# A change to a kernel

A Trainium2 kernel in raw Bass. Each change is traced through the code before it is run; then its result is given, and at the end why.

## The inputs

The reference program's inputs, by name, type and shape:

~~~text
x: float32 [6250, 128]
src: int32 [200000]
dst: int32 [200000]
edge_weight: float32 [200000]
L0_gnn_weight: float32 [3, 128, 128]
L0_gnn_w_ih: float32 [384, 128]
L0_gnn_w_hh: float32 [384, 128]
L0_gnn_b_ih: float32 [384]
L0_gnn_b_hh: float32 [384]
L1_gnn_W0: float32 [128, 128]
L1_gnn_b0: float32 [128]
L1_gnn_W1: float32 [128, 128]
L1_gnn_b1: float32 [128]
L1_gnn_W2: float32 [128, 128]
L1_gnn_b2: float32 [128]
~~~

## The kernel

This version passes the check below. Parts that the changes do not touch are left out, as marked.

~~~python
from contextlib import ExitStack
import concourse.bass as bass
from concourse import mybir
# ... lines 4 to 9 stand in the diff
N_NODES = 6250
N_EDGES = 200000
N_LAYERS = 3
# ... lines 13 to 20 left out
TILES = -(-N_NODES // P)
NODES = TILES * P
# ... lines 23 to 25 left out
GW = NODES // GROUPS
# ... lines 27 to 29 left out
SLABS = 7
SH = TILES // SLABS
ROW = TILES * SUB
# ... lines 33 to 42 stand in the diff
STRIPS_PER_GATHER = WIN * LANES // SUB
BATCHES_PER_GATHER = STRIPS_PER_GATHER * STRIP_BATCHES
EB = 125
BLOCKS = N_EDGES // EB
# ... lines 47 to 53 stand in the diff
        def sb(name, shape, dt=F32):
            return ctx.enter_context(nc.sbuf_tensor(name, shape, dt))
        def sem(name):
            return ctx.enter_context(nc.semaphore(name))
        adj_w = nc.dram_tensor("adj_w", [SIZE + P], F32).ap()
        adj_c = nc.dram_tensor("adj_c", [SIZE + P], F32).ap()
        adj_h = nc.dram_tensor("adj_h", [SIZE], F16).ap()
        def strip_rows(adj):
            return adj[0:SIZE].rearrange("(u p e) -> u p e", p=P, e=ROW)
# ... lines 63 to 69 stand in the diff
            return shared[:, NODES + i * GW:NODES + (i + 1) * GW]
        Y = sb("Y", [P, TILES, P])
        ring = sb("ring", [P, SLABS, PARTS, SH, SUB])
        ident = sb("ident", [P, P])
# ... lines 74 to 88 left out
        x_tops = sb("x_tops", [P, GROUPS])
        x_top = sb("x_top", [P, 1])
        bound = sb("bound", [P, 1])
# ... lines 92 to 108 stand in the diff
        dst_r = sb("dst_r", [EB, EB], I32)
        w_r = sb("w_r", [EB, EB])
        same = sb("same", [EB, EB])
        both = sb("both", [EB, EB])
        junk = sb("junk", [EB, EB])
        earlier = sb("earlier", [EB, EB])
        thresholds = sb("thresholds", [EB, STRIPS - 1])
        tjunk = sb("tjunk", [EB, STRIPS - 1])
        row_id = sb("row_id", [EB, 1])
        w_sum = sb("w_sum", [EB, 1])
        count = sb("count", [EB, 1])
        n_before = sb("n_before", [EB, 1])
        lo_i = sb("lo_i", [EB, 1], I32)
# ... lines 122 to 125 left out
        ps = ctx.enter_context(nc.psum_tensor("ps", [P, 8, 512], F32))
        s_const = sem("s_const")
# ... lines 128 to 137 left out
        s_setp = sem("s_setp")
# ... lines 139 to 161 left out
        s_yh = sem("s_yh")
        s_mark = sem("s_mark")
        s_tops = sem("s_tops")
        s_out = sem("s_out")
        s_first = sem("s_first")
# ... lines 167 to 174 stand in the diff
        s_colv = sem("s_colv")
        s_hot = sem("s_hot")
        s_hotw = sem("s_hotw")
        s_bmm = sem("s_bmm")
        s_bev = sem("s_bev")
# ... lines 180 to 182 left out
        s_mark_dve = sem("s_mark_dve")
        s_mark_pool = sem("s_mark_pool")
        s_mark_pe = sem("s_mark_pe")
# ... lines 186 to 198 stand in the diff
        SET0 = 1
        SET_ALL = SET0 + NC + 3 + 1
        ring_flat = ring[:, :, :, :, :].rearrange("p s u h c -> p (s u h c)")
        def prep(i, dt=F32, width=GATHERS * SLOTS):
            v = ring_flat[0:LANES, i * GATHERS * SLOTS:i * GATHERS * SLOTS + width]
            return v if dt == F32 else v.bitcast(dt)
        def by_window(v, width=SLOTS):
            return v.rearrange("p (g e) -> p g e", e=width)
        strip_w = ring_flat[:, 0:2 * ROW].rearrange("p (b h c) -> p b h c", b=2, h=TILES)
# ... lines 208 to 215 stand in the diff
        Y_low = y_flat[:, NODES // 2:NODES].bitcast(F16).rearrange("p (t f) -> p t f", f=P)
        out_buf = ring_flat[:, 0:NODES].rearrange("p (t f) -> p t f", f=P)
        def group(t, g):
            return t[:, bass.ds(g * GW, GW)]
        def tile_cols(t, n=1):
            return slice(t * P, (t + n) * P)
# ... lines 222 to 227 stand in the diff
            sp.dma_start(w_raw[:, 0:3, :], w_ih.rearrange("(c p) f -> p c f", p=P)).then_inc(s_in, 16)
            sp.dma_start(w_raw[:, 3:6, :], w_hh.rearrange("(c p) f -> p c f", p=P)).then_inc(s_in, 16)
# ... lines 230 to 241 stand in the diff
                with sp.Fori(0, GATHERS) as t:
                    for b in range(STRIPS_PER_GATHER):
                        u = STRIPS_PER_GATHER * t + b
                        sp.wait_ge(s_bev, 2 * BUFS + 2 * STRIP_BATCHES * (u + 1))
                        for adj, strip in ((adj_w, strip_w), (adj_h, strip_h)):
                            sp.dma_start(strip_rows(adj)[bass.ds(u, 1), :, :].rearrange("o p e -> (o p) e"),
                                         strip[:, b, :, :].rearrange("p h c -> p (h c)"))\
                              .then_inc(s_strip[b], 16)
                        sp.wait_ge(s_strip[b], 32 * (t + 1))
                        sp.sem_inc(s_sfree, 1)
            with sp.Else():
                sp.wait_ge(s_zfill, 1)
# ... lines 254 to 257 left out
                with sp.Fori(0, BLOCKS) as b:
                    edges = bass.ds(b * EB, EB)
                    sp.wait_ge(s_bv, START + BV * b)
                    cols = [(src_c, src), (dst_c, dst)]
                    for k, (t, a) in enumerate(cols):
                        sp.dma_start(t[:, :], a[edges].rearrange("(p o) -> p o", o=1)).then_inc(s_ld[k], 16)
# ... lines 264 to 266 left out
                sp.wait_ge(s_scattered, START + BLOCKS)
            sp.sem_inc(s_built, 1)
            def stream(adj, dest, first):
                with sp.Fori(0, N_LAYERS) as l:
                    with sp.Fori(0, GROUPS) as g:
                        n = (first + l) * GROUPS + g
                        for s in range(SLABS):
                            sp.wait_ge(s_used, SLABS * n + s + 1)
# ... lines 275 to 282 left out
            for j, (c, n) in enumerate(CHUNKS):
                sp.wait_ge(s_outa, j + 1)
# ... lines 285 to 287 left out
                else:
                    sp.dma_start(out[FULL * P:N_NODES, :], out_buf[0:TAIL, FULL, :]).then_inc(s_out, 16)
            sp.wait_ge(s_out, 16 * NC)
        @block.gpsimd
        def _(pool):
            pool.memset(ident[:, :], 0.0).then_inc(s_const, 1)
            pool.memset(earlier[:, :], 1.0).then_inc(s_const, 1)
            pool.wait_ge(s_const, 2)
            pool.affine_select(out=ident[:, :], in_=ident[:, :], compare_op=ALU.not_equal, fill=1.0,
                               base=0, pattern=[[-1, P]], channel_multiplier=1).then_inc(s_const, 1)
            pool.affine_select(out=earlier[:, :], in_=earlier[:, :], compare_op=ALU.is_gt, fill=0.0,
                               base=0, pattern=[[-1, EB]], channel_multiplier=1).then_inc(s_const, 1)
            pool.iota(thresholds[:, :], pattern=[[SUB, STRIPS - 1]], base=SUB, channel_multiplier=0,
                      allow_small_or_imprecise_dtypes=True).then_inc(s_const, 1)
            pool.iota(row_id[:, :], pattern=[[0, 1]], base=0, channel_multiplier=1,
                      allow_small_or_imprecise_dtypes=True).then_inc(s_const, 1)
            pool.memset(eps_t[:, :], EPS).then_inc(s_const, 1)
            pool.memset(averager[:, :], 1.0 / P).then_inc(s_const, 1)
            pool.memset(x_tops[:, :], NORM_BOUND).then_inc(s_const, 1)
            pool.iota(bases[:, :], pattern=[[WIN * LANES, GATHERS]], base=0, channel_multiplier=WIN,
# ... lines 308 to 341 stand in the diff
                    pool.wait_ge(s_bv, START + BV * (b + 1))
                    pool.sem_inc(s_mark_pool, 1)
                    for adj, val, s in ((adj_w, w_sum, s_scw), (adj_c, count, s_scc)):
                        pool.indirect_dma_start(out=adj.rearrange("(e o) -> e o", o=1),
                                                out_offset=bass.IndirectOffsetOnAxis(ap=cell[:, 0:1], axis=0),
                                                in_=val[:, :], in_offset=None, compute_op=ALU.add).then_inc(s, 16)
                    pool.wait_ge(s_scw, 16 * (b + 1))
                    pool.wait_ge(s_scc, 16 * (b + 1))
                    pool.sem_inc(s_scattered, 1)
        @block.tensor
        def _(pe):
            pe.sem_inc(s_used, SLABS)
            pe.sem_inc(s_evac, FREE)
            pe.sem_inc(s_gate, FREE)
            for s in (s_gv, s_rz, s_n, s_ye, s_bv, s_scattered):
                pe.sem_inc(s, START)
            pe.sem_inc(s_bmm, BUFS)
            pe.sem_inc(s_bev, 2 * BUFS)
            pe.sem_inc(s_sfree, AHEAD)
            pe.sem_inc(s_cent, AHEAD)
            pe.sem_inc(s_std, AHEAD)
            pe.wait_ge(s_const, N_CONST)
            pe.wait_ge(s_in, 16 * N_IN)
            for j, (c, n) in enumerate(CHUNKS):
                if j >= 2:
                    pe.wait_ge(s_setv, SET0 + j - 1)
                for k in range(n):
                    mm = pe.transpose(ps[:, 6 + j % 2, k * P:(k + 1) * P], Y[:, c + k, :], ident[:, :])
                mm.then_inc(s_setp, 1)
            for j in range(9):
                mm = pe.transpose(ps[:, j // 4, (j % 4) * P:(j % 4 + 1) * P], w_raw[:, j, :], ident[:, :])
            mm.then_inc(s_setp, 1)
            pe.wait_ge(s_setv, SET_ALL)
            def node_major(layer, w):
                for j, (c, n) in enumerate(CHUNKS):
                    pe.wait_ge(s_ye, START + NC * layer + max(j - 1, 0))
                    for k in range(n):
                        mm = pe.matmul(ps[:, 6 + j % 2, k * P:(k + 1) * P], xT[:, tile_cols(c + k)], w,
                                       start=True, stop=True)
                    mm.then_inc(s_yp, 1)
                pe.wait_ge(s_ye, START + NC * layer + NC)
                pe.sem_inc(s_mark_pe, 1)
            def aggregate(n, bank, last=True):
                pe.wait_ge(s_evac, n + 1)
                for s in range(SLABS):
                    pe.wait_ge(s_slab[s], 16 * (n + 1))
                    for k in range(SH):
                        h = s * SH + k
                        mm = pe.matmul(ps[:, bank, 0:GW], Y[:, h, :], ring[:, s, :, k, :],
                                       start=(h == 0), stop=(last and h == TILES - 1))
                    mm.then_inc(s_used, 1)
            def gates(n, par, g):
                xg = xT[:, bass.ds(g * GW, GW)]
                pe.wait_ge(s_evac, FREE + n + 1)
                pe.wait_ge(s_rz, START + 2 * n)
                pe.wait_ge(s_gv, START + GV * n)
                for bank, c in ((2, 0), (3, 1)):
                    pe.matmul(ps[:, bank, 0:GW], wT[:, c, :], aggS[par], start=True, stop=False)
# ... lines 400 to 433 stand in the diff
                n0 = l * GROUPS
                pe.wait_ge(s_gv, START + GV * n0)
                node_major(l, gw[:, bass.ds(l, 1), :].rearrange("p o f -> p (o f)"))
# ... lines 437 to 465 left out
            with pe.If(fits):
                with pe.Fori(0, N_LAYERS) as l:
# ... lines 468 to 473 left out
                    pe.transpose(ps[:, 3, 0:P], w_row[:, :], ident[:, :]).then_inc(s_bnd, 1)
                    pe.wait_ge(s_sc, SC * l + 9)
                    for j, (c, n) in enumerate(CHUNKS):
                        pe.wait_ge(s_ye, START + NC * layer + max(j - 3, 0))
                        for k in range(n):
                            mm = pe.matmul(ps[:, 4 + j % 4, k * P:(k + 1) * P], xT[:, tile_cols(c + k)], wcur[:, :],
                                           start=True, stop=True)
                        mm.then_inc(s_yp, 1)
                    pe.wait_ge(s_ye, START + NC * layer + NC)
                    pe.sem_inc(s_mark_pe, 1)
                    with pe.Fori(0, GROUPS // 2) as i:
                        for par in range(2):
                            n = n0 + 2 * i + par
                            pe.wait_ge(s_evac, n + 1)
                            for s in range(SLABS):
                                pe.wait_ge(s_slab[s], 16 * (n + 1))
                                for k in range(SH):
                                    for part in (Y_high, Y_low):
                                        mm = pe.matmul(ps[:, par, 0:GW], part[:, s * SH + k, :], ring_h[:, s, :, k, :],
                                                       start=(s == 0 and k == 0 and part is Y_high), stop=False)
                                mm.then_inc(s_used, 1)
# ... lines 495 to 510 left out
            for j, (c, n) in enumerate(CHUNKS):
# ... lines 512 to 514 left out
                for k in range(n):
                    mm = pe.transpose(ps[:, 4 + j % 4, k * P:(k + 1) * P], xT[:, tile_cols(c + k)], ident[:, :])
                mm.then_inc(s_outp, 1)
        @block.scalar
        def _(act):
# ... lines 520 to 523 left out
            for k, b in enumerate((b0, b1, b2)):
                act.dma_start(bg[:, k:k + 1], b.rearrange("(p o) -> p o", o=1)).then_inc(s_in, 16)
            def evac(n, par):
                act.wait_ge(s_used, SLABS * (n + 2))
                act.wait_ge(s_gate, n + 1)
                act.activation(aggS[par], ps[:, par, 0:GW], ACT.Copy).then_inc(s_evac, 1)
# ... lines 530 to 534 left out
                act.wait_ge(s_gv, START + GV * n + 2)
                act.activation(n_t, t_t, ACT.Tanh).then_inc(s_n, 1)
# ... lines 537 to 557 stand in the diff
                evac(n0, 0)
                with act.Fori(0, GROUPS // 2 - 1) as i:
# ... lines 560 to 567 left out
            def layer_norm(which):
                with act.Fori(0, GROUPS) as g:
                    act.wait_ge(s_cent, AHEAD + which * GROUPS + g + 1)
                    act.activation(group(y_flat, g), group(xT, g), ACT.Square).then_inc(s_sq, 1)
# ... lines 572 to 578 left out
            with act.Fori(0, GROUPS) as g:
                act.wait_ge(s_norm, g + 1)
                act.activation(group(resT, g), group(xT, g), ACT.Copy).then_inc(s_res, 1)
            with act.If(fits):
                with act.Fori(0, N_LAYERS) as l:
                    for j, (c, n) in enumerate(CHUNKS):
                        act.wait_ge(s_yp, NC * (N_LAYERS + l) + j + 1)
# ... lines 586 to 604 left out
            for j, (c, n) in enumerate(CHUNKS):
                act.wait_ge(s_outp, j + 1)
                act.activation(out_buf[:, c:c + n, :],
                               ps[:, 4 + j % 4, 0:n * P].rearrange("p (t f) -> p t f", f=P), ACT.Copy)\
                   .then_inc(s_outa, 1)
        @block.vector
        def _(dve):
            dve.memset(Y[:, FULL, :], 0.0).then_inc(s_setv, 1)
            for j, (c, n) in enumerate(CHUNKS):
                dve.wait_ge(s_setp, j + 1)
                dve.tensor_copy(xT[:, tile_cols(c, n)], ps[:, 6 + j % 2, 0:n * P]).then_inc(s_setv, 1)
            dve.wait_ge(s_setp, NC + 1)
            for j in range(3):
                n = min(4, 9 - 4 * j)
                dve.tensor_copy(wT[:, 4 * j:4 * j + n, :], ps[:, j, 0:n * P].rearrange("p (c f) -> p c f", f=P))\
                   .then_inc(s_setv, 1)
# ... lines 621 to 688 stand in the diff
                    for s in s_ld:
                        dve.wait_ge(s, 16 * (b + 1))
                    dve.wait_ge(s_scattered, START + b)
                    done = [0]
                    def step(ins):
                        done[0] += 1
                        ins.then_inc(s_bv, 1)
                        if done[0] < BV:
                            dve.wait_ge(s_bv, START + BV * b + done[0])
                    strip, major, minor, col, rep, keep, m1, m2 = (scal[:, i:i + 1] for i in range(8))
                    step(dve.tensor_scalar(same[:, :], src_r[:, :], src_c[:, 0:1], None, ALU.is_equal))
                    step(dve.scalar_tensor_tensor(out=both[:, :], in0=dst_r[:, :], scalar=dst_c[:, 0:1], in1=same[:, :],
                                                  op0=ALU.is_equal, op1=ALU.mult))
# ... lines 702 to 707 left out
                    step(dve.tensor_scalar(tjunk[:, :], thresholds[:, :], m1, 0.0, ALU.is_le, ALU.add,
                                           accum_out=strip))
# ... lines 710 to 723 left out
                    dve.sem_inc(s_mark_dve, 1)
# ... lines 725 to 729 left out
            def take_node_major(layer):
                for j, (c, n) in enumerate(CHUNKS):
                    dve.wait_ge(s_yp, NC * layer + j + 1)
                    dve.tensor_copy(Y[:, c:c + n, :], ps[:, 6 + j % 2, 0:n * P].rearrange("p (c f) -> p c f", f=P))\
                       .then_inc(s_ye, 1)
            with dve.Fori(0, N_LAYERS) as l:
                take_node_major(l)
                with dve.Fori(0, GROUPS) as g:
# ... lines 738 to 742 left out
                    dve.scalar_tensor_tensor(out=t_t, in0=ps[:, 5, 0:GW], scalar=bhh[:, 2:3], in1=r_t,
                                             op0=ALU.add, op1=ALU.mult).then_inc(s_gv, 1)
                    dve.wait_ge(s_gv, START + GV * n + 1)
                    dve.scalar_tensor_tensor(out=t_t, in0=ps[:, 4, 0:GW], scalar=bih[:, 2:3], in1=t_t,
                                             op0=ALU.add, op1=ALU.add).then_inc(s_gv, 1)
                    dve.wait_ge(s_n, START + n + 1)
                    dve.tensor_tensor(xg, xg, n_t, ALU.subtract).then_inc(s_gv, 1)
# ... lines 750 to 753 left out
                    dve.tensor_tensor(xg, xg, n_t, ALU.add).then_inc(s_gv, 1)
            def layer_norm(which):
                with dve.Fori(0, GROUPS) as g:
                    dve.tensor_tensor(group(xT, g), group(xT, g), group(resT, g), ALU.add).then_inc(s_sum, 1)
# ... lines 758 to 763 left out
                with dve.Fori(0, GROUPS) as g:
                    n = which * GROUPS + g
                    dve.wait_ge(s_std, AHEAD + n + 1)
                    dve.reciprocal(group(y_flat, g), group(y_flat, g)).then_inc(s_rec, 1)
                    dve.wait_ge(s_rec, n + 1)
                    dve.tensor_tensor(group(xT, g), group(xT, g), group(y_flat, g), ALU.mult).then_inc(s_norm, 1)
            dve.wait_ge(s_gv, START + GV * N_LAYERS * GROUPS)
            layer_norm(0)
            with dve.If(fits):
                with dve.Fori(0, N_LAYERS) as l:
# ... lines 774 to 776 left out
                    def sc_step(ins, wait=True):
                        scaled[0] += 1
                        ins.then_inc(s_sc, 1)
                        if wait:
                            dve.wait_ge(s_sc, SC * l + scaled[0])
                    def one(t):
# ... lines 783 to 794 left out
                    sc_step(dve.tensor_copy(bcur[:, :], bg[:, bass.ds(l, 1)]), wait=False)
                    assert scaled[0] == SC
                    for j, (c, n) in enumerate(CHUNKS):
                        dve.wait_ge(s_yh, NC * l + j + 1)
                        dve.tensor_tensor(Y_low[:, c:c + n, :],
                                          ps[:, 4 + j % 4, 0:n * P].rearrange("p (t f) -> p t f", f=P),
                                          Y_high[:, c:c + n, :], ALU.subtract).then_inc(s_ye, 1)
                    with dve.Fori(0, GROUPS) as g:
                        dve.wait_ge(s_evac, FREE + layer * GROUPS + g + 1)
                        dve.sem_inc(s_mark, 1)
                        dve.tensor_reduce(x_tops[:, bass.ds(g, 1)], group(xT, g), mybir.AxisListType.X, ALU.max)\
                           .then_inc(s_tops, 1)
                    dve.wait_ge(s_tops, (l + 1) * GROUPS)
            with dve.Else():
                with dve.Fori(0, N_LAYERS) as l:
                    dve.wait_ge(s_evac, FREE + (N_LAYERS + l) * GROUPS)
                    dve.tensor_copy(wcur[:, :], wT[:, bass.ds(6 + l, 1), :].rearrange("p o f -> p (o f)")).then_inc(s_cur, 1)
                    dve.tensor_copy(bcur[:, :], bg[:, bass.ds(l, 1)]).then_inc(s_cur, 1)
                    take_node_major(N_LAYERS + l)
# ... lines 814 to 820 stand in the diff
    import concourse.bacc as _bacc
# ... lines 822 to 827 stand in the diff
        arrays[f"in_{name}"] = a
        args.append(nc.dram_tensor(f"in_{name}", a.shape, _mybir.dt.from_np(a.dtype), kind="ExternalInput").ap())
    args.append(nc.dram_tensor("out_0", (N_NODES, P), _mybir.dt.float32, kind="ExternalOutput").ap())
    gnn_program(nc, *args)
    r = _run(nc, [arrays], core_ids=[0])
    return r.results[0]["out_0"]
~~~

## The check

Each version is built for the chip and then run in the instruction-level simulator with its race detector on. The run must end, and the outputs must be finite and agree with the reference within bounds. A version can fail by a data race, a semaphore race, a deadlock, NaN or inf, wrong values, a read of memory that it has not written, or a refusal by the build. The simulator fills memory that was never written with NaN and refuses most reads of bytes that still belong to an earlier tile.

## Change 1, to the kernel above

~~~diff
--- before.py
+++ after.py
@@ -4,6 +4,7 @@
 F32 = mybir.dt.float32
 I32 = mybir.dt.int32
 F16 = mybir.dt.float16
+BF16 = mybir.dt.bfloat16
 ALU = mybir.AluOpType
 ACT = mybir.ActivationFunctionType
 P = 128
@@ -33,10 +34,13 @@
 SIZE = STRIPS * P * ROW
 WIN = 2
 SLOTS = P
+SHARE = SLOTS // WIN
 LANES = 112
 GATHERS = NODES // WIN // LANES
 WINDOWS = GATHERS * LANES
-KEYS = WIN * TILES
+FOREIGN = P
+PREPS = 4
+PG = GATHERS // PREPS
 BATCH = 4
 BUFS = 4
 STRIP_BATCHES = SUB // WIN // BATCH
@@ -47,7 +51,7 @@
 CHUNK = 4
 CHUNKS = [(c, min(CHUNK, TILES - c)) for c in range(0, TILES, CHUNK)]
 NC = len(CHUNKS)
-def gnn_program(nc, x, src, dst, edge_weight, gnn_w, w_ih, w_hh, b_ih, b_hh,
+def gnn_program(nc, x, src, dst, firsts, edge_weight, gnn_w, w_ih, w_hh, b_ih, b_hh,
                 W0, b0, W1, b1, W2, b2, out):
     ctx = ExitStack()
     with ctx:
@@ -63,7 +67,7 @@
         def strips(adj):
             return adj[0:SIZE].rearrange("(u p h c) -> p u h c", p=P, h=TILES, c=SUB)
         xT = sb("xT", [P, NODES])
-        shared = sb("shared", [P, 3 * WINDOWS])
+        shared = sb("shared", [P, 3 * (WINDOWS + LANES)])
         columns = shared[:, :].rearrange("p (k w) -> p k w", k=3)
         resT = shared[:, 0:NODES]
         def gate_buffer(i):
@@ -92,17 +96,27 @@
         expo = sb("expo", [P, 1], I32)
         scale = sb("scale", [P, 1], I32)
         unscale = sb("unscale", [P, 1], I32)
-        firsts = nc.dram_tensor("firsts", [BLOCKS], I32).ap()
         bases = sb("bases", [LANES, GATHERS])
         n_blocks = sb("n_blocks", [LANES, GATHERS])
         in_block = sb("in_block", [LANES, GATHERS])
         block_i = sb("block_i", [LANES, GATHERS], I32)
-        start_i = sb("start_i", [LANES, GATHERS], I32)
-        covered = sb("covered", [LANES, 1])
+        starts = sb("starts", [LANES, GATHERS])
+        starts_i = sb("starts_i", [LANES, GATHERS], I32)
+        below = sb("below", [LANES, WIN + 1, GATHERS])
+        places = sb("places", [LANES, WIN, GATHERS])
+        degrees = sb("degrees", [LANES, WIN, GATHERS])
+        take = sb("take", [LANES, WIN, GATHERS + 2])
+        take_i = sb("take_i", [LANES, WIN, GATHERS + 2], I32)
+        take_now = sb("take_now", [LANES, WIN], I32)
+        slot_lo = sb("slot_lo", [LANES, WIN, GATHERS + 1])
+        slot_hi = sb("slot_hi", [LANES, WIN, GATHERS + 1])
+        disorder = sb("disorder", [LANES, PREPS])
+        covered = sb("covered", [LANES, 2])
+        slot_iota = sb("slot_iota", [LANES, SHARE])
         ones = sb("ones", [LANES, 1])
         flag = sb("flag", [1, 1], I32)
         iota_lo = sb("iota_lo", [P, P])
-        iota_key = sb("iota_key", [P, KEYS])
+        iota_key = sb("iota_key", [P, TILES])
         src_c = sb("src_c", [EB, 1], I32)
         dst_c = sb("dst_c", [EB, 1], I32)
         src_r = sb("src_r", [EB, EB], I32)
@@ -167,8 +181,10 @@
         s_pv = sem("s_pv")
         s_rows = sem("s_rows")
         s_wdst = sem("s_wdst")
+        s_take = sem("s_take")
         s_wsrc = sem("s_wsrc")
         s_wwgt = sem("s_wwgt")
+        s_key = sem("s_key")
         s_cov = sem("s_cov")
         s_flag = sem("s_flag")
         s_colp = sem("s_colp")
@@ -186,13 +202,21 @@
         GV = 5
         BV = 19
         N_IN = 17
-        N_CONST = 13
+        N_CONST = 17
         AHEAD = 2
-        PREP_CNT = 1 + GATHERS
-        PREP_START = PREP_CNT + 2 + 4
-        PREP_COVER = PREP_START + 4
-        PREP_ALL = PREP_COVER + 4
-        COL_BANKS = 3 * GATHERS // 4
+        KEY_STEPS = 7
+        QUARTER = BATCHES_PER_GATHER // 4
+        BLOCK_STEPS, START_STEPS, DEGREE_STEPS = PG + 2, 4, 9
+        order = [("block", 0)]
+        for c in range(1, PREPS):
+            order += [("block", c), ("start", c - 1)] + ([("degree", c - 2)] if c > 1 else [])
+        order += [("start", PREPS - 1), ("degree", PREPS - 2), ("degree", PREPS - 1)]
+        BLOCKS_READY, STARTS_READY, steps = {}, {}, 1
+        for kind, c in order:
+            steps += {"block": BLOCK_STEPS, "start": START_STEPS, "degree": DEGREE_STEPS}[kind]
+            if kind != "degree":
+                (BLOCKS_READY if kind == "block" else STARTS_READY)[c] = steps
+        PREP_ALL = steps + 9
         START = 1
         FREE = 2
         SC = 9
@@ -208,8 +232,21 @@
         strip_h = ring_flat[:, 2 * ROW:3 * ROW].bitcast(F16).rearrange("p (b h c) -> p b h c", b=2, h=TILES)
         y_flat = Y[:, :, :].rearrange("p t f -> p (t f)")
         hot_lo = y_flat[:, 0:BUFS * BATCH * P].rearrange("p (b w l) -> p b w l", b=BUFS, w=BATCH)
-        hot_key = y_flat[:, BUFS * BATCH * P:BUFS * BATCH * (P + 2 * KEYS)].rearrange(
-            "p (b w k x) -> p b w k x", b=BUFS, w=BATCH, k=2)
+        after_lo = BUFS * BATCH * P
+        hot_key = y_flat[:, after_lo:after_lo + BUFS * BATCH * TILES].rearrange("p (b w x) -> p b w x", b=BUFS, w=BATCH)
+        after_key = after_lo + BUFS * BATCH * TILES
+        hot_weight = y_flat[:, after_key:after_key + BUFS * BATCH * TILES]\
+            .rearrange("p (b w x) -> p b w x", b=BUFS, w=BATCH)
+        after_weight = after_key + BUFS * BATCH * TILES
+        bits_lo, bits_key = (
+            y_flat[:, start:start + BUFS * BATCH * width].bitcast(BF16)
+            .rearrange("p (b w x h) -> p b w x h", b=BUFS, w=BATCH, h=2)[:, :, :, :, 1]
+            for start, width in ((0, P), (after_lo, TILES)))
+        def stage(i, dt=F32):
+            v = y_flat[0:LANES, after_weight + i * SLOTS:after_weight + (i + 1) * SLOTS]
+            return v if dt == F32 else v.bitcast(dt)
+        src_now, weight_now, key_now, lo_now, int_now, from_lo, to_hi = range(7)
+        SPARE = BATCH * WIN * TILES
         ring_h = ring_flat[:, 0:SLABS * GW * SH // 2].bitcast(F16).rearrange(
             "p (s u h c) -> p s u h c", s=SLABS, u=PARTS, h=SH)
         Y_high = y_flat[:, 0:NODES // 2].bitcast(F16).rearrange("p (t f) -> p t f", f=P)
@@ -222,6 +259,8 @@
         block = ctx.enter_context(nc.Block())
         @block.sync
         def _(sp):
+            sp.dma_start(prep(4, I32, BLOCKS), firsts.rearrange("(o b) -> o b", o=1).to_broadcast([LANES, BLOCKS]))\
+              .then_inc(s_first, 16)
             sp.wait_ge(s_setv, 1)
             sp.dma_start(Y[:, 0:FULL, :], x[0:FULL * P, :].rearrange("(t p) f -> p t f", p=P)).then_inc(s_in, 16)
             sp.dma_start(Y[0:TAIL, FULL, :], x[FULL * P:N_NODES, :]).then_inc(s_in, 16)
@@ -230,12 +269,6 @@
             for k, w in enumerate((W0, W1, W2)):
                 sp.dma_start(w_raw[:, 6 + k, :], w).then_inc(s_in, 16)
             sp.dma_start(gw[:, :, :], gnn_w.rearrange("l i o -> i l o")).then_inc(s_in, 16)
-            with nc.allow_non_contiguous_dma(reason="one destination of each block"):
-                sp.dma_start(firsts.rearrange("(b o) -> b o", o=1),
-                             dst.rearrange("(b e) -> b e", e=EB)[:, 0:1]).then_inc(s_first, 16)
-            sp.wait_ge(s_first, 16)
-            sp.dma_start(prep(4, I32, BLOCKS), firsts.rearrange("(o b) -> o b", o=1).to_broadcast([LANES, BLOCKS]))\
-              .then_inc(s_first, 16)
             sp.wait_ge(s_flag, 1)
             fits = sp.value_load(flag[0:1, 0:1], min_val=0, max_val=1)
             with sp.If(fits):
@@ -308,34 +341,75 @@
                       allow_small_or_imprecise_dtypes=True).then_inc(s_const, 1)
             pool.iota(iota_lo[:, :], pattern=[[1, P]], base=0, channel_multiplier=0,
                       allow_small_or_imprecise_dtypes=True).then_inc(s_const, 1)
-            pool.iota(iota_key[:, :], pattern=[[1, KEYS]], base=0, channel_multiplier=0,
+            pool.iota(iota_key[:, :], pattern=[[1, TILES]], base=-FOREIGN, channel_multiplier=0,
+                      allow_small_or_imprecise_dtypes=True).then_inc(s_const, 1)
+            pool.iota(slot_iota[:, :], pattern=[[1, SHARE]], base=0, channel_multiplier=0,
                       allow_small_or_imprecise_dtypes=True).then_inc(s_const, 1)
             pool.memset(ones[:, :], 1.0).then_inc(s_const, 1)
-            pool.wait_ge(s_pv, PREP_CNT + 2)
+            pool.memset(take[:, :, :], 0.0).then_inc(s_const, 1)
+            pool.memset(slot_lo[:, :, :], 0.0).then_inc(s_const, 1)
+            pool.memset(slot_hi[:, :, :], 0.0).then_inc(s_const, 1)
             rows = by_window(prep(3, I32, GATHERS * EB), EB)
-            for g in range(GATHERS):
-                pool.indirect_dma_start(out=rows[:, g, :], out_offset=None, in_=dst.rearrange("(b e) -> b e", e=EB),
-                                        in_offset=bass.IndirectOffsetOnAxis(ap=block_i[:, g:g + 1], axis=0))\
-                    .then_inc(s_rows, 16)
-            pool.wait_ge(s_pv, PREP_START)
-            for i, arr, dt, s in ((1, dst, I32, s_wdst), (0, src, I32, s_wsrc), (2, edge_weight, F32, s_wwgt)):
-                for g in range(GATHERS):
-                    pool.indirect_dma_start(out=by_window(prep(i, dt))[:, g, :], out_offset=None,
-                                            in_=arr.rearrange("(e o) -> e o", o=1),
-                                            in_offset=bass.IndirectOffsetOnAxis(ap=start_i[:, g:g + 1], axis=0))\
-                        .then_inc(s, 16)
+            def gather_blocks(c):
+                pool.wait_ge(s_pv, BLOCKS_READY[c])
+                for g in range(c * PG, (c + 1) * PG):
+                    pool.indirect_dma_start(out=rows[:, g, :], out_offset=None, in_=dst.rearrange("(b e) -> b e", e=EB),
+                                            in_offset=bass.IndirectOffsetOnAxis(ap=block_i[:, g:g + 1], axis=0))\
+                        .then_inc(s_rows, 16)
+            def gather_destinations(c):
+                pool.wait_ge(s_pv, STARTS_READY[c])
+                for g in range(c * PG, (c + 1) * PG):
+                    pool.indirect_dma_start(out=by_window(prep(1, I32))[:, g, :], out_offset=None,
+                                            in_=dst.rearrange("(e o) -> e o", o=1),
+                                            in_offset=bass.IndirectOffsetOnAxis(ap=starts_i[:, g:g + 1], axis=0))\
+                        .then_inc(s_wdst, 16)
+            gather_blocks(0)
+            for c in range(1, PREPS):
+                gather_blocks(c)
+                gather_destinations(c - 1)
+            gather_destinations(PREPS - 1)
             pool.wait_ge(s_flag, 1)
             fits = pool.value_load(flag[0:1, 0:1], min_val=0, max_val=1)
             with pool.If(fits):
-                pool.wait_ge(s_colv, COL_BANKS)
+                def gather(arr, dt, to, s):
+                    for d in range(WIN):
+                        pool.indirect_dma_start(out=stage(to, dt)[:, d * SHARE:(d + 1) * SHARE], out_offset=None,
+                                                in_=arr.rearrange("(e o) -> e o", o=1),
+                                                in_offset=bass.IndirectOffsetOnAxis(ap=take_now[:, d:d + 1], axis=0))\
+                            .then_inc(s, 16)
+                def gather_sources(t):
+                    pool.tensor_copy(take_now[:, :].rearrange("p (d o) -> p d o", o=1), take_i[:, :, bass.ds(t, 1)])\
+                        .then_inc(s_take, 1)
+                    pool.wait_ge(s_take, t + 1)
+                    pool.sem_inc(s_mark_pool, 1)
+                    gather(src, I32, src_now, s_wsrc)
+                pool.wait_ge(s_pv, PREP_ALL)
+                pool.wait_ge(s_setp, NC)
+                gather_sources(0)
+                gather(edge_weight, F32, weight_now, s_wwgt)
+                pool.wait_ge(s_key, KEY_STEPS)
+                pool.wait_ge(s_colp, 1)
+                pool.wait_ge(s_wwgt, 16 * WIN)
+                gather_sources(1)
+                gather(edge_weight, F32, weight_now, s_wwgt)
                 with pool.Fori(0, GATHERS) as t:
+                    pool.wait_ge(s_colv, t + 1)
                     for k in range(BATCHES_PER_GATHER):
+                        if k == QUARTER:
+                            pool.wait_ge(s_key, KEY_STEPS * (t + 2))
+                            pool.wait_ge(s_wwgt, 16 * WIN * (t + 2))
+                            pool.sem_inc(s_mark_pool, 1)
+                            gather_sources(t + 2)
+                        if k == 2 * QUARTER:
+                            pool.wait_ge(s_colp, t + 2)
+                            pool.sem_inc(s_mark_pool, 1)
+                            gather(edge_weight, F32, weight_now, s_wwgt)
                         n = BATCHES_PER_GATHER * t + k
                         pool.wait_ge(s_hot, 2 * n + 1)
                         pool.sem_inc(s_mark_pool, 1)
                         weight = columns[:, 2, bass.ds(BATCH * n, BATCH)].rearrange("p (w o) -> p w o", o=1)
-                        pool.tensor_tensor(hot_key[:, k % BUFS, :, 1, :], hot_key[:, k % BUFS, :, 0, :],
-                                           weight.to_broadcast([P, BATCH, KEYS]), ALU.mult).then_inc(s_hotw, 1)
+                        pool.tensor_tensor(hot_weight[:, k % BUFS, :, :], hot_key[:, k % BUFS, :, :],
+                                           weight.to_broadcast([P, BATCH, TILES]), ALU.mult).then_inc(s_hotw, 1)
             with pool.Else():
                 pool.wait_ge(s_zero, 16 * 2 * STRIPS)
                 with pool.Fori(0, BLOCKS) as b:
@@ -400,34 +474,37 @@
                     pe.matmul(ps[:, bank, 0:GW], wT[:, 3 + c, :], xg, start=False, stop=True)
                 pe.matmul(ps[:, 4, 0:GW], wT[:, 2, :], aggS[par], start=True, stop=True)
                 pe.matmul(ps[:, 5, 0:GW], wT[:, 5, :], xg, start=True, stop=True).then_inc(s_gate, 1)
-            pe.wait_ge(s_pv, PREP_COVER)
-            pe.matmul(ps[0:1, 4, 0:1], covered[:, :], ones[:, :], start=True, stop=True).then_inc(s_cov, 1)
             pe.wait_ge(s_pv, PREP_ALL)
-            pe.wait_ge(s_wwgt, 16 * GATHERS)
+            for c in range(2):
+                mm = pe.matmul(ps[0:1, 4, 0:1], covered[:, c:c + 1], ones[:, :], start=(c == 0), stop=(c == 1))
+            mm.then_inc(s_cov, 1)
             pe.wait_ge(s_flag, 1)
-            for j in range(COL_BANKS):
-                kind, first = divmod(4 * j, GATHERS)
-                values = by_window(prep((5, 1, 2)[kind]))
-                if j >= 4:
-                    pe.wait_ge(s_colv, j - 3)
-                for k in range(4):
-                    mm = pe.transpose(ps[:, j % 4, k * LANES:(k + 1) * LANES], values[:, first + k, :],
-                                      ident[0:LANES, 0:LANES])
-                mm.then_inc(s_colp, 1)
             fits = pe.value_load(flag[0:1, 0:1], min_val=0, max_val=1)
             with pe.If(fits):
-                pe.wait_ge(s_colv, COL_BANKS)
+                def slots_to_partitions(t):
+                    pe.wait_ge(s_key, KEY_STEPS * (t + 1))
+                    pe.wait_ge(s_wwgt, 16 * WIN * (t + 1))
+                    for kind, v in enumerate((key_now, lo_now, weight_now)):
+                        mm = pe.transpose(ps[:, kind, SPARE:SPARE + LANES], stage(v), ident[0:LANES, 0:LANES])
+                    mm.then_inc(s_colp, 1)
+                slots_to_partitions(0)
                 with pe.Fori(0, GATHERS) as t:
                     for k in range(BATCHES_PER_GATHER):
+                        if k == 2 * QUARTER:
+                            pe.wait_ge(s_colv, t + 1)
+                            slots_to_partitions(t + 1)
                         n = BATCHES_PER_GATHER * t + k
+                        buf = k % BUFS
+                        pe.wait_ge(s_hot, 2 * n + 2)
                         pe.wait_ge(s_hotw, n + 1)
-                        pe.wait_ge(s_hot, 2 * n + 2)
                         pe.wait_ge(s_bev, 2 * (n + 1))
-                        for w in range(BATCH):
-                            place = ps[:, 2 * (k % BUFS) + w // 2, (w % 2) * 256:(w % 2) * 256 + 2 * KEYS]
-                            mm = pe.matmul(place, hot_lo[:, k % BUFS, w, :],
-                                           hot_key[:, k % BUFS, w, :, :].rearrange("p k x -> p (k x)"),
-                                           start=True, stop=True)
+                        for lo, key, kind in ((bits_lo, bits_key, 0), (hot_lo, hot_weight, 1)):
+                            for w in range(BATCH):
+                                for d in range(WIN):
+                                    slots = slice(d * SHARE, (d + 1) * SHARE)
+                                    at = (w * WIN + d) * TILES
+                                    mm = pe.matmul(ps[:, 2 * buf + kind, at:at + TILES], lo[slots, buf, w, :],
+                                                   key[slots, buf, w, :], start=True, stop=True)
                         mm.then_inc(s_bmm, 1)
             pe.wait_ge(s_built, 1)
             with pe.Fori(0, N_LAYERS) as l:
@@ -537,21 +614,25 @@
             act.wait_ge(s_flag, 1)
             fits = act.value_load(flag[0:1, 0:1], min_val=0, max_val=1)
             with act.If(fits):
+                def take_columns(t):
+                    act.wait_ge(s_colp, t + 1)
+                    act.activation(columns[:, :, bass.ds(LANES * t, LANES)], ps[:, 0:3, SPARE:SPARE + LANES], ACT.Copy)\
+                       .then_inc(s_colv, 1)
+                take_columns(0)
                 with act.Fori(0, GATHERS) as t:
                     for k in range(BATCHES_PER_GATHER):
+                        if k == 2 * QUARTER:
+                            take_columns(t + 1)
                         n = BATCHES_PER_GATHER * t + k
                         b, part = divmod(k, STRIP_BATCHES)
                         if part == 0:
                             act.wait_ge(s_sfree, STRIPS_PER_GATHER * t + b + 1)
                         act.wait_ge(s_bmm, BUFS + n + 1)
-                        banks = ps[:, 2 * (k % BUFS):2 * (k % BUFS) + 2, :].rearrange("p b (w x) -> p (b w) x", w=2)
-                        for kind in range(2):
-                            strip = (strip_h, strip_w)[kind]
+                        for kind, strip in enumerate((strip_h, strip_w)):
                             cells = strip[:, b, :, part * BATCH * WIN:(part + 1) * BATCH * WIN]
-                            act.activation(
-                                cells.rearrange("p h (w d) -> p w d h", d=WIN),
-                                banks[:, :, kind * KEYS:(kind + 1) * KEYS].rearrange("p w (d h) -> p w d h", d=WIN),
-                                ACT.Copy).then_inc(s_bev, 1)
+                            act.activation(cells.rearrange("p h c -> p c h"),
+                                           ps[:, 2 * (k % BUFS) + kind, 0:SPARE].rearrange("p (c h) -> p c h", h=TILES),
+                                           ACT.Copy).then_inc(s_bev, 1)
             act.wait_ge(s_setv, SET_ALL)
             with act.Fori(0, N_LAYERS) as l:
                 n0 = l * GROUPS
@@ -621,68 +702,102 @@
             dve.tensor_tensor(brz[:, :], bih[:, 0:2], bhh[:, 0:2], ALU.add).then_inc(s_setv, 1)
             dve.wait_ge(s_const, N_CONST)
             prepared = [0]
-            def prep_step(ins, wait=True):
+            def prep_step(ins):
                 prepared[0] += 1
                 ins.then_inc(s_pv, 1)
-                if wait:
-                    dve.wait_ge(s_pv, prepared[0])
-            dve.wait_ge(s_first, 32)
+                dve.wait_ge(s_pv, prepared[0])
+            dve.wait_ge(s_first, 16)
             firsts_f = prep(5, F32, BLOCKS)
             prep_step(dve.tensor_copy(firsts_f, prep(4, I32, BLOCKS)))
-            for g in range(GATHERS):
-                prep_step(dve.tensor_scalar(prep(0, F32, BLOCKS), firsts_f, bases[:, g:g + 1], 0.0, ALU.is_lt, ALU.add,
-                                            accum_out=n_blocks[:, g:g + 1]))
-            prep_step(dve.tensor_scalar(n_blocks[:, :], n_blocks[:, :], -1.0, 0.0, ALU.add, ALU.max))
-            prep_step(dve.tensor_copy(block_i[:, :], n_blocks[:, :]))
-            dve.wait_ge(s_rows, 16 * GATHERS)
             rows = by_window(prep(3, I32, GATHERS * EB), EB)
-            below = by_window(prep(5, F32, GATHERS * EB), EB)
-            base_of = bases[:, :].rearrange("p (g o) -> p g o", o=1)
-            prep_step(dve.tensor_tensor(below, rows, base_of.to_broadcast([LANES, GATHERS, EB]), ALU.is_lt))
-            prep_step(dve.tensor_reduce(in_block[:, :], below, mybir.AxisListType.X, ALU.add))
-            prep_step(dve.scalar_tensor_tensor(out=in_block[:, :], in0=n_blocks[:, :], scalar=float(EB),
-                                               in1=in_block[:, :], op0=ALU.mult, op1=ALU.add))
-            prep_step(dve.tensor_scalar(start_i[:, :], in_block[:, :], float(N_EDGES - SLOTS), None, ALU.min))
-            assert prepared[0] == PREP_START
-            dve.wait_ge(s_wdst, 16 * GATHERS)
-            rel, inside = prep(3), prep(4)
-            prep_step(dve.tensor_tensor(by_window(rel), by_window(prep(1, I32)),
-                                        base_of.to_broadcast([LANES, GATHERS, SLOTS]), ALU.subtract))
-            prep_step(dve.tensor_scalar(inside, rel, 0.0, None, ALU.is_ge))
-            prep_step(dve.scalar_tensor_tensor(out=prep(5), in0=rel, scalar=float(WIN), in1=inside,
-                                               op0=ALU.is_lt, op1=ALU.mult))
-            prep_step(dve.tensor_tensor_reduce(inside, inside, prep(5), 1.0, 0.0, ALU.mult, ALU.add, covered[:, :]))
-            assert prepared[0] == PREP_COVER
+            def base_of(part, width):
+                return bases[:, part].rearrange("p (g o) -> p g o", o=1).to_broadcast([LANES, PG, width])
+            def prepare_block(c, part):
+                for g in range(c * PG, (c + 1) * PG):
+                    prep_step(dve.tensor_scalar(prep(0, F32, BLOCKS), firsts_f, bases[:, g:g + 1], 0.0, ALU.is_lt,
+                                                ALU.add, accum_out=n_blocks[:, g:g + 1]))
+                prep_step(dve.tensor_scalar(n_blocks[:, part], n_blocks[:, part], -1.0, 0.0, ALU.add, ALU.max))
+                prep_step(dve.tensor_copy(block_i[:, part], n_blocks[:, part]))
+            def prepare_start(c, part):
+                dve.wait_ge(s_rows, 16 * (c + 1) * PG)
+                less = by_window(prep(4, F32, PG * EB), EB)
+                prep_step(dve.tensor_tensor(less, rows[:, part, :], base_of(part, EB), ALU.is_lt))
+                prep_step(dve.tensor_reduce(in_block[:, part], less, mybir.AxisListType.X, ALU.add))
+                prep_step(dve.scalar_tensor_tensor(out=starts[:, part], in0=n_blocks[:, part], scalar=float(EB),
+                                                   in1=in_block[:, part], op0=ALU.mult, op1=ALU.add))
+                prep_step(dve.tensor_scalar(starts_i[:, part], starts[:, part], float(N_EDGES - SLOTS), None, ALU.min))
+            def prepare_degree(c, part):
+                dve.wait_ge(s_wdst, 16 * (c + 1) * PG)
+                rel, less = by_window(prep(2, F32, PG * SLOTS)), by_window(prep(4, F32, PG * SLOTS))
+                prep_step(dve.tensor_tensor(rel, by_window(prep(1, I32))[:, part, :], base_of(part, SLOTS),
+                                            ALU.subtract))
+                for d in range(WIN + 1):
+                    prep_step(dve.tensor_scalar(less, rel, float(d), None, ALU.is_lt))
+                    prep_step(dve.tensor_reduce(below[:, d, part], less, mybir.AxisListType.X, ALU.add))
+                falls = less[:, :, 0:SLOTS - 1]
+                prep_step(dve.tensor_tensor(falls, rel[:, :, 0:SLOTS - 1], rel[:, :, 1:SLOTS], ALU.is_gt))
+                prep_step(dve.tensor_scalar(falls, falls, 1.0, 0.0, ALU.mult, ALU.add, accum_out=disorder[:, c:c + 1]))
+            for kind, c in order:
+                part = slice(c * PG, (c + 1) * PG)
+                {"block": prepare_block, "start": prepare_start, "degree": prepare_degree}[kind](c, part)
+            real = slice(0, GATHERS)
+            prep_step(dve.tensor_scalar(starts[:, :], starts[:, :], float(N_EDGES - SLOTS), None, ALU.min))
+            prep_step(dve.tensor_tensor(places[:, :, :], below[:, 0:WIN, :],
+                                        starts[:, :].rearrange("p (o g) -> p o g", o=1)
+                                        .to_broadcast([LANES, WIN, GATHERS]), ALU.add))
+            prep_step(dve.tensor_tensor(degrees[:, :, :], below[:, 1:WIN + 1, :], below[:, 0:WIN, :], ALU.subtract))
+            prep_step(dve.tensor_scalar(take[:, :, real], places[:, :, :], float(N_EDGES - SHARE), None, ALU.min))
+            prep_step(dve.tensor_copy(take_i[:, :, :], take[:, :, :]))
+            prep_step(dve.tensor_tensor(slot_lo[:, :, real], places[:, :, :], take[:, :, real], ALU.subtract))
+            prep_step(dve.tensor_tensor(slot_hi[:, :, real], slot_lo[:, :, real], degrees[:, :, :], ALU.add))
+            prep_step(dve.tensor_scalar(degrees[:, :, :], degrees[:, :, :], float(SHARE), 0.0, ALU.min, ALU.add,
+                                        accum_out=covered[:, 0:1]))
+            prep_step(dve.tensor_scalar(disorder[:, :], disorder[:, :], float(-1), 0.0, ALU.mult, ALU.add,
+                                        accum_out=covered[:, 1:2]))
+            assert prepared[0] == PREP_ALL
             dve.wait_ge(s_cov, 1)
             dve.tensor_scalar(flag[:, :], ps[0:1, 4, 0:1], float(N_EDGES), None, ALU.is_equal).then_inc(s_flag, 1)
-            dve.wait_ge(s_wsrc, 16 * GATHERS)
-            prep_step(dve.tensor_scalar(prep(4, I32), prep(0, I32), 7, None, ALU.logical_shift_right))
-            prep_step(dve.scalar_tensor_tensor(out=prep(5), in0=rel, scalar=float(TILES), in1=prep(4, I32),
-                                               op0=ALU.mult, op1=ALU.add))
-            prep_step(dve.tensor_scalar(prep(4, I32), prep(0, I32), P - 1, None, ALU.bitwise_and))
-            prep_step(dve.tensor_copy(prep(1), prep(4, I32)))
-            assert prepared[0] == PREP_ALL
-            for j in range(COL_BANKS):
-                kind, first = divmod(4 * j, GATHERS)
-                dve.wait_ge(s_colp, j + 1)
-                dve.tensor_copy(columns[:, kind, first * LANES:(first + 4) * LANES], ps[:, j % 4, 0:4 * LANES])\
-                   .then_inc(s_colv, 1)
-            dve.wait_ge(s_colv, COL_BANKS)
+            dve.wait_ge(s_flag, 1)
             fits = dve.value_load(flag[0:1, 0:1], min_val=0, max_val=1)
             with dve.If(fits):
+                def by_share(v):
+                    return v.rearrange("p (d e) -> p d e", e=SHARE)
+                def make_keys(t):
+                    made = [0]
+                    def key_step(ins):
+                        made[0] += 1
+                        ins.then_inc(s_key, 1)
+                        dve.wait_ge(s_key, KEY_STEPS * t + made[0])
+                    def edge_of(bounds):
+                        return bounds[:, :, bass.ds(t, 1)].to_broadcast([LANES, WIN, SHARE])
+                    slot = slot_iota[:, :].rearrange("p (o e) -> p o e", o=1).to_broadcast([LANES, WIN, SHARE])
+                    key_step(dve.tensor_tensor(by_share(stage(from_lo)), slot, edge_of(slot_lo), ALU.is_ge))
+                    key_step(dve.tensor_tensor(by_share(stage(to_hi)), slot, edge_of(slot_hi), ALU.is_lt))
+                    key_step(dve.tensor_tensor(stage(to_hi), stage(to_hi), stage(from_lo), ALU.mult))
+                    dve.wait_ge(s_wsrc, 16 * WIN * (t + 1))
+                    key_step(dve.tensor_scalar(stage(int_now, I32), stage(src_now, I32), 7, None,
+                                               ALU.logical_shift_right))
+                    key_step(dve.scalar_tensor_tensor(out=stage(key_now), in0=stage(to_hi), scalar=float(-FOREIGN),
+                                                      in1=stage(int_now, I32), op0=ALU.mult, op1=ALU.add))
+                    key_step(dve.tensor_scalar(stage(int_now, I32), stage(src_now, I32), P - 1, None, ALU.bitwise_and))
+                    key_step(dve.tensor_copy(stage(lo_now), stage(int_now, I32)))
+                    assert made[0] == KEY_STEPS
+                make_keys(0)
                 with dve.Fori(0, GATHERS) as t:
+                    dve.wait_ge(s_colv, t + 1)
                     for k in range(BATCHES_PER_GATHER):
+                        if k == QUARTER:
+                            dve.wait_ge(s_colp, t + 1)
+                            make_keys(t + 1)
                         n = BATCHES_PER_GATHER * t + k
                         dve.wait_ge(s_bmm, n + 1)
                         def column(kind, width):
                             c = columns[:, kind, bass.ds(BATCH * n, BATCH)].rearrange("p (w o) -> p w o", o=1)
                             return c.to_broadcast([P, BATCH, width])
-                        dve.tensor_tensor(hot_key[:, k % BUFS, :, 0, :],
-                                          iota_key[:, :].rearrange("p (o x) -> p o x", o=1).to_broadcast([P, BATCH, KEYS]),
-                                          column(0, KEYS), ALU.is_equal).then_inc(s_hot, 1)
-                        dve.tensor_tensor(hot_lo[:, k % BUFS, :, :],
-                                          iota_lo[:, :].rearrange("p (o x) -> p o x", o=1).to_broadcast([P, BATCH, P]),
-                                          column(1, P), ALU.is_equal).then_inc(s_hot, 1)
+                        for hot, iota, kind, width in ((hot_key, iota_key, 0, TILES), (hot_lo, iota_lo, 1, P)):
+                            values = iota[:, :].rearrange("p (o x) -> p o x", o=1).to_broadcast([P, BATCH, width])
+                            dve.tensor_tensor(hot[:, k % BUFS, :, :], values, column(kind, width), ALU.is_equal)\
+                               .then_inc(s_hot, 1)
             with dve.Else():
                 dve.memset(ring_flat[:, 0:ROW], 0.0).then_inc(s_zfill, 1)
                 with dve.Fori(0, BLOCKS) as b:
@@ -814,7 +929,7 @@
             dve.wait_ge(s_evac, FREE + 2 * N_LAYERS * GROUPS)
             dve.wait_ge(s_res, GROUPS)
             layer_norm(1)
-_INS = ['x', 'src', 'dst', 'edge_weight', 'L0_gnn_weight', 'L0_gnn_w_ih', 'L0_gnn_w_hh', 'L0_gnn_b_ih', 'L0_gnn_b_hh',
+_INS = ['x', 'src', 'dst', 'firsts', 'edge_weight', 'L0_gnn_weight', 'L0_gnn_w_ih', 'L0_gnn_w_hh', 'L0_gnn_b_ih', 'L0_gnn_b_hh',
         'L1_gnn_W0', 'L1_gnn_b0', 'L1_gnn_W1', 'L1_gnn_b1', 'L1_gnn_W2', 'L1_gnn_b2']
 def kernel(**inputs):
     import numpy as _np
@@ -822,6 +937,7 @@
     from concourse import mybir as _mybir
     from concourse.bass_utils import run_bass_kernel_spmd as _run
     nc = _bacc.Bacc("TRN2", target_bir_lowering=False, num_devices=1)
+    inputs["firsts"] = inputs["dst"][::EB]
     arrays, args = {}, []
     for name in _INS:
         a = _np.ascontiguousarray(inputs[name])
~~~

### Trace

1. The diff in order:
   - BF16, SHARE=64, PREPS=4 and PG=7 are added, and KEYS is removed.
   - `firsts` becomes an input.
   - `shared` grows to 3*(3136+112) columns.
   - Small buffers are added (`starts`, `below`, `take`, `slot_lo` and others), and `iota_key` narrows to 49.
   - Semaphores `s_take` and `s_key` are added, N_CONST goes to 17, and the `order` table is added.
   - `hot_key`, `hot_weight`, the bf16 views and seven `stage` buffers are laid out inside Y.
   - SP loads `firsts` at once.
   - Pool gathers blocks and destinations in quarters, then sources and weights per gather inside the loop.
   - PE transposes slots into the SPARE columns of banks 0-2 and runs K=64 matmuls.
   - ACT copies the columns and evacuates one bank per kind.
   - DVE does staged preparation and `make_keys`.
   - The host slices `dst[::EB]`.

2. Sizes. TILES is 49, NODES 6272, GATHERS 6272/2/112 = 28. Two strip buffers indexed by b in range(STRIPS_PER_GATHER) give SUB=112, hence 28 batches per gather and QUARTER=7. In `y_flat`, `hot_lo` ends at 2048, `hot_key` at 2832, `hot_weight` at 3616, and the stages end at 3616+896 = 4512, below 6272. SPARE = 4*2*49 = 392, and 392+112 = 504 fits a 512-column bank. SBUF growth is about 3 KiB, and the full total cannot be formed from the printed lines.

3. Do the counts agree? N_CONST gains `slot_iota`, `take`, `slot_lo` and `slot_hi`, so 13+4 = 17. A block takes 7+2 steps, a start 4, and a degree 1+6+2 = 9. The final list is nine calls, so `assert prepared[0] == PREP_ALL` holds. BLOCKS_READY[0] = 10, BLOCKS_READY[1] = 19, and start 0 ends at 23. Pool's order (blocks 0, blocks 1, destinations 0, and so on) follows this table without a circular wait.

4. Preparation memory. `firsts_f` lives in prep(5) until block 3, and nothing else writes prep(5). prep(4) is consumed by the first copy, which ends before `less` takes those bytes. `rel` uses prep(2), rows prep(3), destinations prep(1). These do not overlap.

5. `dve.wait_ge(s_rows, 16 * (c + 1) * PG)` asks for 112 at c=0. By then DVE has finished block 1, so Pool may have passed `pool.wait_ge(s_pv, BLOCKS_READY[c])` and issued seven more gathers on `s_rows`. Can those fill the 112? The Trainium skill's DMA page says that in-flight DMAs sharing a semaphore can satisfy a wait before the earlier one has landed. No line separates them, and `s_wdst` has the same pattern. This is a genuine hazard; rows could be read before they land. Whether the detector treats one Pool queue's increments as ordered is not shown.

6. Numerics. 1.0 is 0x3F800000, and its upper half 0x3F80 is bf16 1.0. `[:, :, :, :, 1]` picks that half in little-endian order. Products of 0 and 1 are exact. `iota_key` starts at -128, and keys are high bits minus 128 inside the range, so foreign slots never match. The coverage sum is clipped degrees minus disorder, compared with N_EDGES. The values close.

7. Prefetch bounds. `take` has 30 columns, and t+2 reaches 29. `slot_lo` has 29, and t+1 reaches 28. `columns` holds 29*112 = 3248, and `take_columns(28)` ends there. The pad columns are zeroed before `s_const` reaches 17, so indices 28 and 29 gather from edge 0. All in bounds.

8. Reuse of `take_now`. `gather_sources(t + 2)` follows `pool.wait_ge(s_wwgt, 16 * WIN * (t + 2))`, so the previous weight gather has finished reading the offsets. `src_now` is protected by `s_key`, and `weight_now` by `pool.wait_ge(s_colp, t + 2)`. Inside the loop these lines close it.

9. The last trip, t=27. At k=7 Pool issues `gather_sources(29)`, and at k=14 the weight gather for 29. Sources total 30 groups of 32, or 960, and weights likewise. Who waits for 960? DVE's last is `make_keys(28)`: `s_wsrc` at 32*29 = 928. PE's last is `slots_to_partitions(28)`: `s_wwgt` at 928. Pool's last is 32*(27+2) = 928. Unchanged omitted lines date from a version whose totals were 16*28 = 448, so none can order these new final gathers.

10. Where do those gathers write? `stage(src_now)` and `stage(weight_now)` are y_flat[0:112, 3616:3872], which is Y tiles 28 to 30. Afterwards `take_node_major(0)` executes `dve.tensor_copy(Y[:, c:c + n, :], ...)` over every tile of Y, including these. DVE reaches it through `s_yp`, which PE raises after `s_built`. SP raises that after strip transfers that depend on ACT's evacuations. ACT needs PE and DVE results, and Pool's `s_hotw` after k=14 shows only that Pool issued the gather, not that it completed. The DMA write and the DVE write to the same bytes have no ordering: a data race present in every run of the `fits` branch.

11. PSUM. At k=14 PE writes transposes to banks 0, 1 and 2. Its k=13 wait proves evacuation only through batch 9, so ACT may be reading batch 12 in banks 0 and 1. Columns 0:392 and 392:504 are disjoint. The PSUM page says that a TensorE write and a ScalarE read collide by bank and quadrant even at disjoint columns. No wait in `slots_to_partitions` covers ACT's reads. In reverse, PE's batch 16 needs only batch 12 evacuated and may write bank 0 during `take_columns`, which ACT runs after batch 13. Both are unordered bank conflicts.

12. The K=64 matmuls for d=0 and d=1 start at partitions 0 and 64 and write one bank. The same page warns of different row tiles in one bank. Whether the simulator flags that pair is not shown.

13. Deadlock. PE at k=14 needs keys t+1, made at DVE's k=7, and weights issued a trip earlier. DVE needs sources issued a trip earlier. ACT's `take_columns(t + 1)` follows PE's transposes, and `s_colv` at t+2 comes after. No cycle appears.

14. Weighing. The partial waits of step 5 come earliest in time but depend on the treatment of one queue's completions. The unawaited last gathers into Y and the bank overlaps are unordered accesses to memory that no printed line closes. The forecast is a data race.

Verdict before the run: it fails with a data race (chance of passing: 27 in 100).

### Result

The version failed with a semaphore race.

~~~text
SemaphoreRace: DVE (I-4122) waits for semaphore $151 s_rows >= 112, which can be met by Pool (I-553) (incremented it to 16), Pool (I-556) (incremented it to 32), Pool (I-559) (incremented it to 48), Pool (I-562) (incremented it to 64), Pool (I-565) (incremented it to 80), Pool (I-568) (incremented it to 96), Pool (I-571) (incremented it to 112) and also by Pool (I-556) (incremented it to 32), Pool (I-559) (incremented it to 48), Pool (I-562) (incremented it to 64), Pool (I-565) (incremented it to 80), Pool (I-568) (incremented it to 96), Pool (I-571) (incremented it to 112), Pool (I-575) (incremented it to 128): on hardware the wait may pass after either.
~~~

## Trying a fix

Step 5 found it: DVE's `s_rows >= 112` counts seven gathers, yet I-575, the eighth, can replace I-553. `s_wdst` repeats the slip, so each quarter needs its own semaphore. The final gathers of steps 9 and 10, which no wait covers, get full-count waits too.

~~~diff
--- before.py
+++ after.py
@@ -180,6 +180,6 @@
         s_first = sem("s_first")
         s_pv = sem("s_pv")
-        s_rows = sem("s_rows")
-        s_wdst = sem("s_wdst")
+        s_rows = [sem(f"s_rows{c}") for c in range(PREPS)]
+        s_wdst = [sem(f"s_wdst{c}") for c in range(PREPS)]
         s_take = sem("s_take")
         s_wsrc = sem("s_wsrc")
@@ -356,5 +356,5 @@
                     pool.indirect_dma_start(out=rows[:, g, :], out_offset=None, in_=dst.rearrange("(b e) -> b e", e=EB),
                                             in_offset=bass.IndirectOffsetOnAxis(ap=block_i[:, g:g + 1], axis=0))\
-                        .then_inc(s_rows, 16)
+                        .then_inc(s_rows[c], 16)
             def gather_destinations(c):
                 pool.wait_ge(s_pv, STARTS_READY[c])
@@ -363,5 +363,5 @@
                                             in_=dst.rearrange("(e o) -> e o", o=1),
                                             in_offset=bass.IndirectOffsetOnAxis(ap=starts_i[:, g:g + 1], axis=0))\
-                        .then_inc(s_wdst, 16)
+                        .then_inc(s_wdst[c], 16)
             gather_blocks(0)
             for c in range(1, PREPS):
@@ -720,5 +720,5 @@
                 prep_step(dve.tensor_copy(block_i[:, part], n_blocks[:, part]))
             def prepare_start(c, part):
-                dve.wait_ge(s_rows, 16 * (c + 1) * PG)
+                dve.wait_ge(s_rows[c], 16 * PG)
                 less = by_window(prep(4, F32, PG * EB), EB)
                 prep_step(dve.tensor_tensor(less, rows[:, part, :], base_of(part, EB), ALU.is_lt))
@@ -728,5 +728,5 @@
                 prep_step(dve.tensor_scalar(starts_i[:, part], starts[:, part], float(N_EDGES - SLOTS), None, ALU.min))
             def prepare_degree(c, part):
-                dve.wait_ge(s_wdst, 16 * (c + 1) * PG)
+                dve.wait_ge(s_wdst[c], 16 * PG)
                 rel, less = by_window(prep(2, F32, PG * SLOTS)), by_window(prep(4, F32, PG * SLOTS))
                 prep_step(dve.tensor_tensor(rel, by_window(prep(1, I32))[:, part, :], base_of(part, SLOTS),
@@ -799,4 +799,6 @@
                             dve.tensor_tensor(hot[:, k % BUFS, :, :], values, column(kind, width), ALU.is_equal)\
                                .then_inc(s_hot, 1)
+                dve.wait_ge(s_wsrc, 16 * WIN * (GATHERS + 2))
+                dve.wait_ge(s_wwgt, 16 * WIN * (GATHERS + 2))
             with dve.Else():
                 dve.memset(ring_flat[:, 0:ROW], 0.0).then_inc(s_zfill, 1)
~~~

Each quarter's semaphore receives exactly 7 * 16 = 112, so no other gather can meet its wait. Six semaphores are added, which should fit. The two final waits ask for 960, the full total of 30 groups, before DVE rewrites Y; Pool's last issues need only key and column steps already made, so no deadlock follows. The bank overlaps of step 11 remain and may now be reported, which weighs most against passing. Chance of passing: 63 in 100.

The patched version failed with a data race.

~~~text
PsumBankConflict: PSUM bank conflict (core 0): PE WRITE(ps) and the earlier PE WRITE(ps) both use PSUM bank 0, partitions 0-31, and nothing orders them: the earlier instruction is PE instruction #64 and engine PE is only synchronized with PE instructions through #63. PSUM collision: two Tensor Engine matmuls from different row tiles (stationary operands at SBUF partitions 0 and 64, tiling mode 64x128) write the same PSUM bank quadrant (partitions 0-127 and 0-127) without ordering. The PE array runs different row tiles of one tiling mode concurrently; on trn2 this is NRT error 1004 (PSUM_COLLISION) at 4 or more fp32 columns per matmul and silently wrong sums at 1-2 columns. Order the two with a semaphore wait, or put them on different banks. (neuron-cc's scheduler fences such pairs, in a pass concourse does not run; Tile serializes the accesses to each PSUM bank.)
[cut]
~~~

### A second try, on top of the first

The run shows that the first fault is gone; step 12's now shows, and the message is cut. PE #64 writes bank 0 and the later PE write follows it only in queue order. For one `w`, the matmuls of d=0 and d=1 take operands from partitions 0 and 64 and share bank `2 * buf + kind`. The change's SHARE=64 split set this off. A repair can part the row tiles: bank `2 * buf + d` does so, with both kinds side by side in 2*4*49 = 392 columns, and ACT reads accordingly. Step 11's overlaps are bank conflicts too, between PE and ACT. At k=14 PE must wait for batches through 13, `2 * BUFS + 2 * n`; at k=16, the first return to bank 0, it must wait for `take_columns(t + 1)`, `s_colv` t+2.

~~~diff
--- before.py
+++ after.py
@@ -493,5 +493,8 @@
                         if k == 2 * QUARTER:
                             pe.wait_ge(s_colv, t + 1)
+                            pe.wait_ge(s_bev, 2 * BUFS + 2 * (BATCHES_PER_GATHER * t + k))
                             slots_to_partitions(t + 1)
+                        if k == 2 * QUARTER + 2:
+                            pe.wait_ge(s_colv, t + 2)
                         n = BATCHES_PER_GATHER * t + k
                         buf = k % BUFS
@@ -503,6 +506,6 @@
                                 for d in range(WIN):
                                     slots = slice(d * SHARE, (d + 1) * SHARE)
-                                    at = (w * WIN + d) * TILES
-                                    mm = pe.matmul(ps[:, 2 * buf + kind, at:at + TILES], lo[slots, buf, w, :],
+                                    at = (kind * BATCH + w) * TILES
+                                    mm = pe.matmul(ps[:, 2 * buf + d, at:at + TILES], lo[slots, buf, w, :],
                                                    key[slots, buf, w, :], start=True, stop=True)
                         mm.then_inc(s_bmm, 1)
@@ -631,6 +634,8 @@
                         for kind, strip in enumerate((strip_h, strip_w)):
                             cells = strip[:, b, :, part * BATCH * WIN:(part + 1) * BATCH * WIN]
-                            act.activation(cells.rearrange("p h c -> p c h"),
-                                           ps[:, 2 * (k % BUFS) + kind, 0:SPARE].rearrange("p (c h) -> p c h", h=TILES),
+                            at = kind * BATCH * TILES
+                            act.activation(cells.rearrange("p h (w d) -> p d w h", d=WIN),
+                                           ps[:, 2 * (k % BUFS):2 * (k % BUFS) + WIN, at:at + BATCH * TILES]
+                                           .rearrange("p d (w h) -> p d w h", h=TILES),
                                            ACT.Copy).then_inc(s_bev, 1)
             act.wait_ge(s_setv, SET_ALL)
~~~

Each bank now receives one row tile from the batches, and the reads map d to the bank and w to the column block, so values stay the same. ACT evacuates batch 13 before it asks for the transposes and copies columns before batch 14, so both waits can be met. Columns still end at 392, below the spare ones. The chief risks are the four-dimensional read and a further fault in the new kernel that the earlier stops hid. Chance of passing: 70 in 100.

The patched version passed the check.

The run confirms that the check finds no race, conflict or wrong value in the patched version; it was not run on a chip. The patch cures both reported faults. Neither the two final DVE waits nor the two for step 11 were tested alone. At k=14 PE now waits until ACT has evacuated every earlier batch, and at k=16 until ACT has also copied the columns; batches 14 and 15 may still be waiting for evacuation then. The first forecast's "need only key and column steps" is false: Pool's last source gather also waits for `s_wwgt` at 928. Its "each quarter needs its own semaphore" is too strict: Pool could instead wait for the full count of one quarter before it issues the next on the same semaphore.

## Why change 1 failed

The deciding rule is on the Trainium skill's DMA page and in the first message: DMAs in flight that share a semaphore may fill a wait before the earlier one has landed, and one queue does not order their completions. The earlier kernel used the same semaphore but waited for `16 * GATHERS`, which needs every increment.

The second fault rests on the Trainium skill's PSUM page: different row tiles may not write one bank and quadrant at the same time, and software has to keep them apart. The earlier matmuls used all 128 partitions of `hot_lo[:, k % BUFS, w, :]`, so they formed no such pair.

On a chip the first fault could harm. `rows` may be read before it lands, giving wrong `in_block` and start positions. No run on a chip shows this.

The trace in hindsight. Step 5 found the cause, including `s_wdst`, but left open "Whether the detector treats one Pool queue's increments as ordered is not shown". The DMA page it cited denies such an order, and this wait comes before everything in the `fits` branch. Step 14 therefore ranked it wrongly as dependent on an unknown, and its forecast of a data race named the wrong kind of failure.

Step 12 also stopped short. It cited the rule on row tiles, left open whether the simulator flags the pair, and step 14 did not weigh it; the second run stopped on it.

Steps 9 to 11 recount correctly, but no run reported their faults. The patched version mends them: DVE waits for 960 on `s_wsrc` and `s_wwgt`, and PE waits on `s_bev` before the transposes of k=14 and on `s_colv` at t + 2 before batch 16.

To carry over. When one wait for all DMAs on a semaphore is split into waits for partial totals, check that a later group's increments are ordered after the earlier wait, or after the increments which that wait counts. If neither holds, they can meet that wait, even from the same queue.
